# A change to a kernel

A Trainium2 kernel in raw Bass. Each change is traced through the code before it is run; then its result is given, and at the end why.

## The inputs

From the reference program:

~~~python
kernel_name = 'mk_conv_seq_d1_conv_nchw512_ab5a8a'
~~~

The reference program's inputs, by name, type and shape:

~~~text
x: float32 [8, 512, 52, 52]
L0_conv_w_off1: float32 [3, 512, 1, 1]
L0_conv_b_off1: float32 [3]
L0_conv_w1: float32 [256, 512, 1, 1]
L0_conv_b1: float32 [256]
L0_conv_g1: float32 [256]
L0_conv_bb1: float32 [256]
L0_conv_m1: float32 [256]
L0_conv_v1: float32 [256]
L0_conv_w_off2: float32 [27, 256, 3, 3]
L0_conv_b_off2: float32 [27]
L0_conv_w2: float32 [512, 256, 3, 3]
L0_conv_b2: float32 [512]
L0_conv_g2: float32 [512]
L0_conv_bb2: float32 [512]
L0_conv_m2: float32 [512]
L0_conv_v2: float32 [512]
~~~

## The kernel

This version passes the check below. Parts that the changes do not touch are left out, as marked.

~~~python
from contextlib import ExitStack
import numpy as np
import concourse.bass as bass
from concourse import mybir
N_IMAGES, C_OUT, HEIGHT, WIDTH = 8, 512, 52, 52
C_MID = C_OUT // 2
IMAGE = HEIGHT * WIDTH
P = 128
PIXELS = N_IMAGES * IMAGE
TILES = PIXELS // P
CHUNK = 13
CHUNKS = TILES // CHUNK
CHUNK_PX = CHUNK * P
TAPS = 9
PLAN = 5 * TAPS
GROUP_TILES = 4
BLOCK_PX = GROUP_TILES * P
SUPER_TILES = (GROUP_TILES,) * (TILES // GROUP_TILES - 1) + (3, 2)
FIRST_TILE = tuple(sum(SUPER_TILES[:s]) for s in range(len(SUPER_TILES)))
# ... lines 20 to 23 left out
GATHERS = 18
VALS = 3
TABLE_ROWS = PIXELS + WIDTH
EPS, SLOPE = 1e-5, 0.1
# ... lines 28 to 35 stand in the diff
TURNS = ((0, 3), (3, 4), (7, 3), (10, 3))
DY = 32
SLOTS = 8
def pixel_constants():
    g = np.arange(PIXELS)
    y, x, first = g % IMAGE // WIDTH, g % WIDTH, g // IMAGE * IMAGE + WIDTH
# ... lines 42 to 54 stand in the diff
    ALU, ACT, AX = mybir.AluOpType, mybir.ActivationFunctionType, mybir.AxisListType
    ds = bass.ds
    table1 = nc.dram_tensor("table1", [TABLE_ROWS, 2 * C_MID], f32, kind="Internal").ap()
    table2 = nc.dram_tensor("table2", [TABLE_ROWS, 2 * C_MID], f32, kind="Internal").ap()
    plan2 = nc.dram_tensor("plan2", [P, TILES + 1, PLAN], f32, kind="Internal").ap()
    KT1 = C_OUT // P
    KT2 = C_MID // P
    N1 = C_MID + 4
    N_OFF = 3 * TAPS
    SLABS = TAPS * KT2
    NORMS = 5
    with ExitStack() as ctx:
        def sb(name, shape, dt=f32):
            return ctx.enter_context(nc.sbuf_tensor(name, shape, dt))
        def sem(name):
            return ctx.enter_context(nc.semaphore(name))
        early = ctx.enter_context(ExitStack())
        def early_sb(name, shape, dt=f32):
            return early.enter_context(nc.sbuf_tensor(name, shape, dt))
# ... lines 74 to 76 left out
        val_lo = sb("val_lo", [P, VALS, KT2, BLOCK_PX], f32r)
        norm2_cols = sb("norm2_cols", [P, NORMS, KT1])
        bias2 = sb("bias2", [P, KT1])
# ... lines 80 to 87 stand in the diff
        h_stage = area_a[:, 0:CHUNK * C_MID].rearrange("p (t c) -> p t c", t=CHUNK)
        h_t = area_a[:, CHUNK * C_MID:CHUNK * C_MID + KT2 * CHUNK_PX].rearrange("p (k n) -> p k n", k=KT2)
        Q_SIZE = P + CHUNK_PX + WIDTH
        area_b = early_sb("area_b", [P, SLOTS * 4 * C_MID + Q_SIZE])
        HALF_SLABS = SLABS // 2
        w2_raw = area_b[:, 0:HALF_SLABS * C_OUT].rearrange("p (s n) -> p s n", s=HALF_SLABS)
        at = HALF_SLABS * C_OUT
# ... lines 95 to 107 stand in the diff
            nonlocal at
            at += n
            assert at <= C_SIZE, at
            return area_c[:, at - n:at]
        woff_sb = part(KT2 * TAPS * DY).rearrange("p (k x n) -> p k x n", k=KT2, x=3)
        weights1 = part(4 * TILES).rearrange("p (q t) -> p q t", q=4)
# ... lines 114 to 186 stand in the diff
                count[0] += 1
                ins.then_inc(done, 1)
                dve.wait_ge(done, count[0])
            return link, count
        def table_writes(eng, table, source, c, half, written):
            j, n = HALVES[half]
            for row, col in ((WIDTH, 0), (0, C_MID)):
                dst = table[ds(c * CHUNK_PX + row + j * P, n * P), col:col + C_MID]
                eng.dma_start(dst.rearrange("(t p) c -> p t c", p=P), source[:, j:j + n, 0:C_MID])\
                    .then_inc(written, 16)
        with ExitStack() as phase:
            def sem(name):
                return phase.enter_context(nc.semaphore(name))
# ... lines 200 to 210 left out
            table_written = [sem("table_written_a"), sem("table_written_b")]
# ... lines 212 to 216 left out
            w2_split = sem("w2_split")
            om_ready = sem("om_ready")
            gate_ready = sem("gate_ready")
# ... lines 220 to 226 stand in the diff
                      for j in range(CHUNK)]
            MOST_BACK = max(X_BACK)
# ... lines 229 to 234 left out
            def _(sp):
                sp.dma_start(w1_sb, w1.rearrange("(k p) n -> p k n", p=P)).then_inc(first_loaded, 16)
                sp.dma_start(norm1_sb, norm1.unsqueeze(0).to_broadcast([P, NORMS, C_MID]))\
                    .then_inc(first_loaded, 16)
                for c in range(CHUNKS):
                    for quarter, (j, n) in enumerate(QUARTERS):
                        if c:
                            sp.wait_ge(x_split, CHUNK * (c - 1) + j + n)
# ... lines 243 to 246 left out
                        if c == 0 and quarter == 0:
                            for dst, src in (
                                (norm2_sb, norm2.unsqueeze(0).to_broadcast([P, NORMS, C_OUT])),
# ... lines 250 to 256 stand in the diff
                                sp.dma_start(dst, src).then_inc(const_loaded, 16)
                            for k in range(KT2):
# ... lines 259 to 262 left out
            def _(pool):
                nc.gpsimd.memset(offsets1_flat[:, 0:C_MID], 0.0).then_inc(edge_cleared, 1)
# ... lines 265 to 277 left out
            def _(pe):
                pe.sem_inc(x_used, MOST_BACK)
# ... lines 280 to 292 left out
            def _(act):
                def root(norm, nth):
                    act.wait_ge(var_ready, nth)
# ... lines 296 to 303 left out
                def copy_y(c, j):
                    for half, (j0, n) in enumerate(HALVES):
                        if j == j0:
                            act.wait_ge(table_written[half], (c + 1) * 32)
                    act.wait_ge(x_used, c * CHUNK + j + 1 + MOST_BACK)
                    nc.scalar.activation(y_stage[:, j, :], y_bank(j)[:, 0:C_MID], ACT.Copy)
                    nc.scalar.activation(offsets1[:, ds(c * CHUNK + j, 1), :],
                                         y_bank(j)[:, C_MID:C_MID + 3].unsqueeze(1), ACT.Copy).then_inc(y_copied, 1)
                    for half, (j0, n) in enumerate(HALVES):
                        if j == j0 + n - 1:
                            act.wait_ge(y_copied, c * CHUNK + 6 + j0 + n)
                            table_writes(act, table1, y_stage, c, half, table_written[half])
# ... lines 316 to 322 stand in the diff
                        upper(c, j)
                        if j >= 2:
# ... lines 325 to 333 left out
                act.sem_inc(y_copied, 6)
                for half in range(2):
                    act.sem_inc(table_written[half], 32)
# ... lines 337 to 347 left out
            def _(dve):
# ... lines 349 to 393 left out
                def plan(nth):
                    tile0, n = PLANS[nth]
                    dve.wait_ge(y_copied, tile0 + n + 6)
                    steps = [0]
                    def link_in_plan(ins):
# ... lines 399 to 405 stand in the diff
                def chunk(c, first=False, last=False, slabs=()):
                    slabs = list(slabs)
# ... lines 408 to 422 left out
                chunk(CHUNKS - 1, last=True)
                plan(1)
# ... lines 425 to 435 stand in the diff
            convolved = sem("convolved")
# ... lines 437 to 480 stand in the diff
                    if t >= SLOTS:
# ... lines 482 to 647 stand in the diff
        gather2 = sb("gather2", [P, GATHERS, 4 * C_MID])
        val = sb("val", [P, VALS, GROUP_TILES, C_MID])
# ... lines 650 to 652 left out
        with ExitStack() as phase:
            def sem(name):
                return phase.enter_context(nc.semaphore(name))
# ... lines 656 to 658 left out
            gathered = [sem(f"gathered2_{s}") for s in range(GATHERS)]
            near_scaled = sem("near_scaled")
            lines_ready = sem("lines_ready")
            line_scaled = sem("line_scaled")
            sampled = sem("sampled3")
# ... lines 664 to 814 left out
                def add_far(it, r, i):
                    dve.wait_ge(near_scaled, units_to(it, r, i))
                    near = gather2[:, slot(r, i), 0:2 * C_MID]
                    nc.vector.scalar_tensor_tensor(out=near, in0=gather2[:, slot(r, i), 2 * C_MID:4 * C_MID],
                                                   scalar=weight(r, i, 1), in1=near,
                                                   op0=ALU.mult, op1=ALU.add).then_inc(lines_ready, 1)
# ... lines 821 to 862 left out
            def _(pe):
                def transpose(it, r):
                    pe.wait_ge(sampled, units_to(it, r, tiles_of(r) - 1))
                    if exists(it, r - 2):
                        pe.wait_ge(lo_ready, taps_to(it, r - 2))
                    for i in range(tiles_of(r)):
                        for kt in range(KT2):
                            last = nc.tensor.transpose(psum_val[:, r % 2, kt, i * P:(i + 1) * P],
                                                       val[:, r % VALS, i, kt * P:(kt + 1) * P], ident[:, :])
                    last.then_inc(transposed, 1)
                def multiply(it, r):
                    n, k = tiles_of(r) * P, r % TAPS
                    pe.wait_ge(lo_ready, taps_to(it, r))
                    for oc in range(KT1):
                        if k == 0 and exists(it, r - 1):
                            pe.wait_ge(evacuated, (super_of(it, r) - 1) * KT1 + oc + 1)
                        for kt in range(KT2):
                            w = k * KT2 + kt
                            for a, b in ((w2_hi, val_hi), (w2_hi, val_lo), (w2_lo, val_hi)):
                                last = nc.tensor.matmul(
# ... lines 883 to 885 left out
                        last.then_inc(multiplied, 1)
                def step(it, r):
                    if exists(it, r):
                        transpose(it, r)
# ... lines 890 to 902 stand in the diff
        "norm1": np.stack([a[n] for n in ("g1", "v1", "m1", "bb1", "b1")]),
        "w_off2": np.pad(a["w_off2"].transpose(3, 1, 2, 0), ((0, 0), (0, 0), (0, 0), (0, DY - 3 * TAPS)))
# ... lines 905 to 907 left out
        "norm2_col": np.stack([a[n] for n in ("g2", "v2", "m2", "bb2", "b2")])
        .reshape(5, C_OUT // P, P).transpose(2, 0, 1),
# ... lines 910 to 916 stand in the diff
    nc = bacc.Bacc("TRN2", target_bir_lowering=False, num_devices=1)
    args = [nc.dram_tensor(k, v.shape, mybir.dt.from_np(v.dtype), kind="ExternalInput").ap()
# ... lines 919 to 923 left out
~~~

## The check

Each version is built for the chip and then run in the instruction-level simulator with its race detector on. The run must end, and the outputs must be finite and agree with the reference within bounds. A version can fail by a data race, a semaphore race, a deadlock, NaN or inf, wrong values, a read of memory that it has not written, or a refusal by the build. The simulator fills memory that was never written with NaN and refuses most reads of bytes that still belong to an earlier tile.

## Change 1, to the kernel above

~~~diff
--- before.py
+++ after.py
@@ -28,8 +28,6 @@
 ROUND = 1.5 * 2.0**23
 HALVES = ((0, 6), (6, 7))
 QUARTERS = ((0, 3), (3, 3), (6, 3), (9, 4))
-BLOCKS = ((0, 3), (3, 3), (6, 3), (9, 2), (11, 2))
-CHUNK_ROWS = CHUNK_PX // WIDTH
 BAND_ROWS = 8
 BAND = BAND_ROWS * WIDTH
 BANDS = ((0, 4), (4, 3), (7, 3), (10, 3))
@@ -42,13 +40,16 @@
     where = np.zeros((TILES + 1, P, 3), np.float32)
     where[0, :, 2] = WIDTH
     where[1:] = np.stack([y, x, first], -1).reshape(TILES, P, 3)
-    shift = np.array([[k // 3 - 1 for k in range(TAPS)] + [k % 3 - 1 for k in range(TAPS)]], np.float32)
-    return where.transpose(1, 0, 2).copy(), shift
+    grid = np.zeros((TILES + 1, P, 2 * TAPS), np.float32)
+    for k in range(TAPS):
+        grid[1:, :, k] = (y + k // 3 - 1).reshape(TILES, P)
+        grid[1:, :, TAPS + k] = (x + k % 3 - 1).reshape(TILES, P)
+    return where.transpose(1, 0, 2).copy(), grid.transpose(1, 0, 2).copy()
 def pieces(first, count):
     end = (first // IMAGE + 1) * IMAGE
     cut = end - first if first < end < first + count else count // 2
     return [((first + o) // IMAGE, (first + o) % IMAGE, o, n) for o, n in ((0, cut), (cut, count - cut))]
-def deformable_kernel(nc, x, w1, norm1, w_off2, w2, norm2, norm2_col, b_off1, b_off2, where, shift,
+def deformable_kernel(nc, x, w1, norm1, w_off2, w2, norm2, norm2_col, b_off1, b_off2, where, grid,
                       identity, out):
     f32, f32r = mybir.dt.float32, mybir.dt.float32r
     u32, u16 = mybir.dt.uint32, mybir.dt.uint16
@@ -80,8 +81,7 @@
         ident = sb("ident", [P, P])
         boff1 = sb("boff1", [P, 3])
         boff2 = sb("boff2", [P, N_OFF])
-        shifts = sb("shifts", [P, 2 * TAPS])
-        plan_sb = early_sb("plan_sb", [P, CHUNK, PLAN])
+        plan_sb = early_sb("plan_sb", [P, CHUNK + 1, PLAN])
         area_a = early_sb("area_a", [P, KT1 * CHUNK_PX + KT1 * N1])
         x_sb = area_a[:, 0:KT1 * CHUNK_PX].rearrange("p (k n) -> p k n", k=KT1)
         w1_sb = area_a[:, KT1 * CHUNK_PX:].rearrange("p (k n) -> p k n", k=KT1)
@@ -95,13 +95,13 @@
         norm1_sb = area_b[:, at:at + NORMS * C_MID].rearrange("p (v n) -> p v n", v=NORMS)
         at += NORMS * C_MID
         norm2_sb = area_b[:, at:at + NORMS * C_OUT].rearrange("p (v n) -> p v n", v=NORMS)
-        gather1 = area_b[:, 0:SLOTS * 4 * C_MID].rearrange("p (s q c) -> p s q c", s=SLOTS, q=4)
+        gather1 = area_b[:, 0:SLOTS * 4 * C_MID].rearrange("p (s n) -> p s n", s=SLOTS)
         at = SLOTS * 4 * C_MID
-        q_sb = area_b[0:3 * DY, at:at + Q_SIZE]
+        q_sb = area_b[0:3 * DY + 1, at:at + Q_SIZE]
         X_SLOTS = 4
         x_hi, x_lo = (v[:, :, :, :].rearrange("p b k n -> p (b k n)")[:, 0:X_SLOTS * C_OUT]
                       .rearrange("p (s k n) -> p s k n", s=X_SLOTS, k=KT1) for v in (val_hi, val_lo))
-        C_SIZE = 4246
+        C_SIZE = 4265
         area_c = early_sb("area_c", [P, C_SIZE])
         at = 0
         def part(n):
@@ -114,73 +114,55 @@
         index1 = part(TILES).bitcast(u32)
         bias1 = part(C_MID)
         where_sb = part((TILES + 1) * 3).rearrange("p (t v) -> p t v", v=3)
-        om = part(CHUNK * N_OFF).rearrange("p (t n) -> p t n", t=CHUNK)
-        spot = part(CHUNK * 2 * TAPS)
-        corner = part(CHUNK * 2 * TAPS)
-        near = part(CHUNK * 2 * TAPS)
-        far = part(CHUNK * 2 * TAPS)
-        gate = part(CHUNK * TAPS)
-        fold = part(3 * DY)
+        om = part(CHUNK * TAPS * 3)
+        WIDE = (CHUNK + 1) * 2 * TAPS
+        spot = part(WIDE)
+        corner = part(WIDE)
+        hat_near = part(WIDE)
+        hat_far = part(WIDE)
+        gate = part((CHUNK + 1) * TAPS)
+        fold = part(DY)[0:3 * DY + 1, :]
+        minus_one = part(1)
+        plus_one = part(1)
         offsets1_flat = part(TILES * 3)
         zeros = part(WIDTH)
         offsets1 = offsets1_flat.rearrange("p (t v) -> p t v", t=TILES)
         psum_t = early.enter_context(nc.psum_tensor("psum_t", [P, 8 * 512], f32))
         gather_cleared = sem("gather_cleared")
-        def offsets_of(tiles, k):
-            return om.rearrange("p t n -> p (t n)")[:, 0:tiles * 3 * k].rearrange("p (t n) -> p t n", t=tiles)
-        def sample_plan(dve, link, gate_ready, om_ready, tiles, k, raw, slot, wts, rows,
-                        gate_count, base=1):
-            n = tiles * 2 * k
-            o = offsets_of(tiles, k)
+        def offsets_of(tiles):
+            return om[:, 0:tiles * 3].rearrange("p (t n) -> p t n", t=tiles)
+        def sample_plan(dve, link, gate_ready, om_ready, tiles, raw, slot, wts, rows, gate_count):
+            n = tiles * 2
+            o = offsets_of(tiles)
             def two(t):
                 return t[:, 0:n].rearrange("p (t v) -> p t v", t=tiles)
             def axis(t, a):
-                return two(t)[:, :, a * k:(a + 1) * k]
-            b_off = (boff1 if k == 1 else boff2)[:, 0:3 * k]
+                return two(t)[:, :, a:a + 1]
             yx = where_sb[:, ds(slot, tiles), 0:2]
             first = where_sb[:, ds(slot, tiles), 2:3]
-            m = gate[:, 0:tiles * k].rearrange("p (t k) -> p t k", k=k)
-            nc.vector.tensor_tensor(o, raw, b_off.unsqueeze(1).to_broadcast([P, tiles, 3 * k]), ALU.add)\
+            m = gate[:, 0:tiles].unsqueeze(2)
+            nc.vector.tensor_tensor(o, raw, boff1[:, 0:3].unsqueeze(1).to_broadcast([P, tiles, 3]), ALU.add)\
                 .then_inc(om_ready, 1)
-            dve.wait_ge(om_ready, gate_count + base)
-            if k == 1:
-                link(nc.vector.tensor_tensor(two(spot), o[:, :, 0:2], yx, ALU.add))
-            else:
-                for a in range(2):
-                    last = nc.vector.tensor_tensor(
-                        axis(spot, a), yx[:, :, a:a + 1].to_broadcast([P, tiles, k]),
-                        shifts[:, a * k:(a + 1) * k].unsqueeze(1).to_broadcast([P, tiles, k]), ALU.add)
-                link(last)
-                link(nc.vector.tensor_tensor(two(spot), o[:, :, 0:2 * k], two(spot), ALU.add))
+            dve.wait_ge(om_ready, gate_count + 1)
+            link(nc.vector.tensor_tensor(two(spot), o[:, :, 0:2], yx, ALU.add))
             link(nc.vector.tensor_scalar(two(corner), two(spot), 0.0, float(HEIGHT - 1), ALU.max, ALU.min))
             link(nc.vector.tensor_scalar(two(corner), two(corner), -0.5, ROUND, ALU.add, ALU.add))
             link(nc.vector.tensor_scalar(two(corner), two(corner), ROUND, None, ALU.subtract))
             link(nc.vector.tensor_tensor(two(spot), two(spot), two(corner), ALU.subtract))
-            link(nc.vector.tensor_scalar(two(near), two(spot), -1.0, 1.0, ALU.mult, ALU.add))
-            link(nc.vector.scalar_tensor_tensor(out=two(near), in0=two(spot), scalar=1.0, in1=two(near),
+            link(nc.vector.tensor_scalar(two(hat_near), two(spot), -1.0, 1.0, ALU.mult, ALU.add))
+            link(nc.vector.scalar_tensor_tensor(out=two(hat_near), in0=two(spot), scalar=1.0, in1=two(hat_near),
                                                 op0=ALU.add, op1=ALU.min))
-            link(nc.vector.tensor_scalar(two(far), two(spot), -1.0, 2.0, ALU.mult, ALU.add))
-            link(nc.vector.scalar_tensor_tensor(out=two(far), in0=two(far), scalar=0.0, in1=two(spot),
+            link(nc.vector.tensor_scalar(two(hat_far), two(spot), -1.0, 2.0, ALU.mult, ALU.add))
+            link(nc.vector.scalar_tensor_tensor(out=two(hat_far), in0=two(hat_far), scalar=0.0, in1=two(spot),
                                                 op0=ALU.max, op1=ALU.min))
             dve.wait_ge(gate_ready, gate_count)
-            if k == 1:
-                for t in (near, far):
-                    last = nc.vector.scalar_tensor_tensor(out=axis(t, 0), in0=axis(t, 0), scalar=0.0, in1=m,
-                                                          op0=ALU.max, op1=ALU.mult)
-                link(last)
-                for q, (ty, tx) in enumerate(((near, near), (far, near), (near, far), (far, far))):
-                    nc.vector.scalar_tensor_tensor(
-                        out=wts(q), in0=axis(tx, 1), scalar=0.0,
-                        in1=axis(ty, 0), op0=ALU.max, op1=ALU.mult)
-            else:
-                for v, t in enumerate((near, far)):
-                    nc.vector.tensor_scalar(wts(v), axis(t, 1), 0.0, None, ALU.max)
-                    nc.vector.scalar_tensor_tensor(out=wts(2 + v), in0=axis(t, 0), scalar=0.0, in1=m,
-                                                   op0=ALU.max, op1=ALU.mult)
+            for v, t in enumerate((hat_near, hat_far)):
+                nc.vector.tensor_scalar(wts(v), axis(t, 1), 0.0, None, ALU.max)
+                nc.vector.scalar_tensor_tensor(out=wts(2 + v), in0=axis(t, 0), scalar=0.0, in1=m,
+                                               op0=ALU.max, op1=ALU.mult)
             link(nc.vector.scalar_tensor_tensor(out=axis(spot, 0), in0=axis(corner, 0), scalar=float(WIDTH),
                                                 in1=axis(corner, 1), op0=ALU.mult, op1=ALU.add))
-            link(nc.vector.tensor_tensor(rows, axis(spot, 0),
-                                         first.to_broadcast([P, tiles, k]), ALU.add))
+            link(nc.vector.tensor_tensor(rows, axis(spot, 0), first, ALU.add))
         def linker(dve, done):
             count = [0]
             def link(ins):
@@ -220,7 +202,7 @@
             chain = sem("chain")
             setup = sem("setup")
             block = phase.enter_context(nc.Block())
-            CONSTS = 9
+            CONSTS = 8
             PLANS = ((0, CHUNK * TAPS), (CHUNK * TAPS, TILES - CHUNK * TAPS))
             X_SLOT = [j % X_SLOTS for j in range(CHUNK - 1)] + [2]
             X_BACK = [next(b for b in range(1, CHUNK) if X_SLOT[(j - b) % CHUNK] == X_SLOT[j])
@@ -250,7 +232,6 @@
                                 (norm2_cols[:, :, :], norm2_col),
                                 (boff1[:, :], b_off1.to_broadcast([P, 3])),
                                 (boff2[:, :], b_off2.to_broadcast([P, N_OFF])),
-                                (shifts[:, :], shift.to_broadcast([P, 2 * TAPS])),
                                 (ident[:, :], identity),
                                 (where_sb, where),
                             ):
@@ -316,7 +297,7 @@
                 def modulation(nth):
                     n = PLANS[nth][1]
                     act.wait_ge(om_ready, nth + 2)
-                    nc.scalar.activation(gate[:, 0:n].unsqueeze(2), offsets_of(n, 1)[:, :, 2:3], ACT.Sigmoid)\
+                    nc.scalar.activation(gate[:, 0:n].unsqueeze(2), offsets_of(n)[:, :, 2:3], ACT.Sigmoid)\
                         .then_inc(gate_ready, 1)
                 def chunk(c, first=False, last=False):
                     for j in range(CHUNK):
@@ -399,7 +380,7 @@
                         steps[0] += 1
                         ins.then_inc(chain, 1)
                         dve.wait_ge(chain, nth * PLAN_STEPS_1 + steps[0])
-                    sample_plan(dve, link_in_plan, gate_ready, om_ready, n, 1, offsets1[:, tile0:tile0 + n, :],
+                    sample_plan(dve, link_in_plan, gate_ready, om_ready, n, offsets1[:, tile0:tile0 + n, :],
                                 tile0 + 1, lambda q: weights1[:, q, tile0:tile0 + n].unsqueeze(2),
                                 index1[:, tile0:tile0 + n].unsqueeze(2), nth + 1)
                     assert steps[0] == PLAN_STEPS_1, steps
@@ -425,11 +406,15 @@
         with ExitStack() as phase:
             def sem(name):
                 return phase.enter_context(nc.semaphore(name))
-            fold_ready = sem("fold_ready")
-            q_cleared = sem("q_cleared")
+            h_other = phase.enter_context(nc.sbuf_tensor("h_other", [P, CHUNK, C_MID], f32))
+            grid_sb = phase.enter_context(nc.sbuf_tensor("grid_sb", [P, 2, CHUNK + 1, 2 * TAPS], f32))
+            const_ready = sem("const_ready")
+            bias_ready = sem("bias_ready")
             gathered = [sem(f"gathered1_{s}") for s in range(SLOTS)]
+            near_scaled = sem("near1_scaled")
+            lines_ready = sem("lines1_ready")
+            upper_added = sem("upper1_added")
             sampled = sem("sampled")
-            summed = sem("summed")
             h_ready = sem("h_ready")
             h_transposed = sem("h_transposed")
             h_t_ready = sem("h_t_ready")
@@ -437,44 +422,71 @@
             folded = sem("folded")
             tail_kept = sem("tail_kept")
             turned = sem("turned")
-            table_written = [sem("table2_written_a"), sem("table2_written_b")]
-            om_ready = sem("om2_ready")
+            table_written = [[sem(f"table2_written_{half}{b}") for half in "ab"] for b in range(2)]
+            grid_loaded = [sem(f"grid_loaded_{b}") for b in range(2)]
             gate_ready = sem("gate2_ready")
+            hat_half = sem("hat_half")
+            hat_ready = sem("hat_ready")
             chain = sem("chain2")
             plan_written = sem("plan_written")
             block = phase.enter_context(nc.Block())
-            def t_bank(j):
-                b = 512 * (j % 4)
-                return psum_t[:, b:b + C_MID]
-            def conv_bank(c, b):
-                at = 512 * (4 + b % 2)
+            BAND_COUNT = CHUNKS * len(BANDS)
+            DRAIN = 14
+            PLACED = 9
+            CHAIN = 7
+            def h_buf(c):
+                return h_other[:, :, :] if c % 2 else h_stage
+            def t_slot(t):
+                at = 512 * (t % 2)
+                return psum_t[:, at:at + C_MID]
+            def conv_bank(band):
+                at = 512 * (2 + band % 2)
                 return psum_t[0:3 * DY, at:at + BAND]
-            def off_bank(c):
-                at = 512 * (6 + c % 2)
-                return psum_t[:, at:at + CHUNK * DY].rearrange("p (t n) -> p t n", t=CHUNK)
+            offs = psum_t[:, 4 * 512:5 * 512].rearrange("p (t n) -> p t n", n=DY)
+            def near_bank(t):
+                at = 512 * (5 + t % 2)
+                return psum_t[:, at:at + 2 * C_MID]
+            bias_psum = psum_t[:, 7 * 512:7 * 512 + C_MID]
             def q_cols(px, n):
                 return slice(P + px, P + px + n)
-            def bands_to(c, b):
-                return c * len(BANDS) + b + 1
-            def band_pieces(c, b, dy):
+            def last_tile(band):
+                c, b = divmod(band, len(BANDS))
+                return c * CHUNK + BANDS[b][0] + BANDS[b][1] - 1
+            BAND_AT = {last_tile(band): band for band in range(BAND_COUNT)}
+            def band_pieces(band, dy):
                 pieces, first = [], 0
                 for r in range(BAND_ROWS):
-                    row = (c * CHUNK_ROWS + b * BAND_ROWS + r) % HEIGHT
+                    row = (band * BAND_ROWS + r) % HEIGHT
                     if (dy, row) in ((0, HEIGHT - 1), (2, 0)):
                         pieces += [(first, r, False), (r, r + 1, True)]
                         first = r + 1
                 return [p for p in pieces + [(first, BAND_ROWS, False)] if p[0] < p[1]]
-            def folds_to(c, b):
-                return sum(len(band_pieces(n // len(BANDS), n % len(BANDS), dy))
-                           for n in range(bands_to(c, b)) for dy in range(3))
+            def folds_to(band):
+                return sum(len(band_pieces(n, dy)) for n in range(band + 1) for dy in range(3))
+            def plan_tiles(c):
+                return CHUNK + (c == CHUNKS - 1)
+            def wide(t, tiles):
+                return t[:, 0:tiles * 2 * TAPS].rearrange("p (t v) -> p t v", t=tiles)
+            def axis(t, tiles, a):
+                return wide(t, tiles)[:, :, a * TAPS:(a + 1) * TAPS]
+            def planned(c, tiles, v):
+                return plan_sb[:, 0:tiles, v * TAPS:(v + 1) * TAPS]
             @block.sync
             def _(sp):
+                def load_grid(c):
+                    n = plan_tiles(c)
+                    sp.dma_start(grid_sb[:, c % 2, 0:n, :], grid[:, c * CHUNK:c * CHUNK + n, :])\
+                        .then_inc(grid_loaded[c % 2], 16)
+                load_grid(0)
+                load_grid(1)
                 for c in range(CHUNKS):
-                    sp.wait_ge(chain, (c + 1) * PLAN_STEPS_2)
-                    sp.dma_start(plan2[:, c * CHUNK:(c + 1) * CHUNK, :], plan_sb[:, :, :]).then_inc(plan_written, 16)
-                sp.wait_ge(chain, (CHUNKS + 1) * PLAN_STEPS_2)
-                sp.dma_start(plan2[:, TILES:TILES + 1, :], plan_sb[:, 0:1, :]).then_inc(plan_written, 16)
-                sp.wait_ge(plan_written, (CHUNKS + 1) * 16)
+                    n = plan_tiles(c)
+                    sp.wait_ge(chain, (c + 1) * (CHAIN + 1))
+                    sp.wait_ge(hat_ready, c + 1)
+                    sp.dma_start(plan2[:, c * CHUNK:c * CHUNK + n, :], plan_sb[:, 0:n, :]).then_inc(plan_written, 16)
+                    if c + 2 < CHUNKS:
+                        load_grid(c + 2)
+                sp.wait_ge(plan_written, CHUNKS * 16)
             @block.gpsimd
             def _(pool):
                 for t in range(TILES):
@@ -482,166 +494,232 @@
                         pool.wait_ge(sampled, t + 1 - SLOTS)
                     pool.sem_inc(gather_cleared, 1)
                     nc.gpsimd.indirect_dma_start(
-                        gather1[:, t % SLOTS, :, :].rearrange("p q c -> p (q c)"), None,
+                        gather1[:, t % SLOTS, :], None,
                         table1, bass.IndirectOffsetOnAxis(ap=index1[:, t:t + 1], axis=0))\
                         .then_inc(gathered[t % SLOTS], 16)
             @block.tensor
             def _(pe):
-                def transpose_h(c, b):
-                    j0, n = BANDS[b]
-                    for j in range(j0, j0 + n):
-                        t = c * CHUNK + j
-                        pe.wait_ge(h_ready, t + 1)
-                        if t >= 4:
-                            pe.wait_ge(h_t_ready, t - 3)
-                        for kt in range(KT2):
-                            last = nc.tensor.transpose(t_bank(t)[:, kt * P:(kt + 1) * P],
-                                                       h_stage[:, j, kt * P:(kt + 1) * P], ident[:, :])
-                        last.then_inc(h_transposed, 1)
-                def convolve(c, b):
-                    j0, n = BANDS[b]
-                    pe.wait_ge(h_t_ready, c * CHUNK + j0 + n)
-                    if bands_to(c, b) > 2:
-                        pe.wait_ge(folded, folds_to(c, b - 2) if b >= 2 else folds_to(c - 1, b + 2))
-                    out_rows = conv_bank(c, b).rearrange("p (r x) -> p r x", x=WIDTH)
-                    for dx in (1, 0, 2):
-                        to, at, w = max(1 - dx, 0), max(dx - 1, 0), WIDTH - abs(dx - 1)
-                        for kt in range(KT2):
-                            h_rows = h_t[:, kt, b * BAND:(b + 1) * BAND].rearrange("p (r x) -> p r x", x=WIDTH)
-                            last = nc.tensor.matmul(out_rows[:, :, to:to + w], woff_sb[:, kt, dx, :],
-                                                    h_rows[:, :, at:at + w],
-                                                    start=(dx == 1 and kt == 0), stop=(dx == 2 and kt == KT2 - 1))
-                    last.then_inc(convolved, 1)
-                def turn(c, first, n):
+                def transpose_h(t):
+                    c, j = divmod(t, CHUNK)
+                    pe.wait_ge(h_ready, t + 1)
+                    if t >= 2:
+                        pe.wait_ge(h_t_ready, t - 1)
+                    for kt in range(KT2):
+                        last = nc.tensor.transpose(t_slot(t)[:, kt * P:(kt + 1) * P],
+                                                   h_buf(c)[:, j, kt * P:(kt + 1) * P], ident[:, :])
+                    last.then_inc(h_transposed, 1)
+                def convolve(band, nth):
+                    dx = (1, 0, 2)[nth]
+                    if nth == 0:
+                        pe.wait_ge(h_t_ready, last_tile(band) + 1)
+                        if band >= 2:
+                            pe.wait_ge(folded, folds_to(band - 2))
+                    out_rows = conv_bank(band).rearrange("p (r x) -> p r x", x=WIDTH)
+                    to, at, w = max(1 - dx, 0), max(dx - 1, 0), WIDTH - abs(dx - 1)
+                    b = band % len(BANDS)
+                    for kt in range(KT2):
+                        h_rows = h_t[:, kt, b * BAND:(b + 1) * BAND].rearrange("p (r x) -> p r x", x=WIDTH)
+                        last = nc.tensor.matmul(out_rows[:, :, to:to + w], woff_sb[:, kt, dx, :],
+                                                h_rows[:, :, at:at + w],
+                                                start=(nth == 0 and kt == 0), stop=(nth == 2 and kt == KT2 - 1))
+                    if nth == 2:
+                        last.then_inc(convolved, 1)
+                def turn(band):
+                    c, b = divmod(band, len(BANDS))
+                    first, n = TURNS[b]
+                    if band == BAND_COUNT - 1:
+                        n += 1
+                    pe.wait_ge(folded, folds_to(band))
+                    if b == 0 and c:
+                        pe.wait_ge(tail_kept, c)
+                        pe.wait_ge(chain, (c - 1) * (CHAIN + 1) + 1)
+                        pe.wait_ge(gate_ready, c)
                     for i in range(first, first + n):
-                        last = nc.tensor.matmul(off_bank(c if i < CHUNK else c + 1)[:, i % CHUNK, 0:N_OFF],
-                                                q_sb[:, q_cols((i - 1) * P, P)], fold[0:3 * DY, 0:N_OFF],
-                                                start=True, stop=True)
+                        last = nc.tensor.matmul(offs[:, i, 0:N_OFF], q_sb[:, q_cols((i - 1) * P, P)],
+                                                fold[:, 0:N_OFF], start=True, stop=True)
                     last.then_inc(turned, 1)
-                def turn_band(c, b):
-                    pe.wait_ge(folded, folds_to(c, b))
-                    if b == 0:
-                        pe.wait_ge(tail_kept, c + 1)
-                        if c >= 2:
-                            pe.wait_ge(om_ready, c - 1)
-                    turn(c, *TURNS[b])
-                pe.wait_ge(fold_ready, 1)
-                pe.wait_ge(q_cleared, 1)
-                for c in range(CHUNKS):
-                    for b in range(len(BANDS)):
-                        transpose_h(c, b)
-                        if b:
-                            turn_band(c, b - 1)
-                        elif c:
-                            turn_band(c - 1, len(BANDS) - 1)
-                        convolve(c, b)
-                turn_band(CHUNKS - 1, len(BANDS) - 1)
-                pe.wait_ge(om_ready, CHUNKS - 1)
-                turn(CHUNKS - 1, CHUNK, 1)
+                pe.wait_ge(const_ready, 1)
+                for t in range(TILES + DRAIN):
+                    if t < TILES:
+                        transpose_h(t)
+                    for nth in range(3):
+                        if t - 3 - nth in BAND_AT:
+                            convolve(BAND_AT[t - 3 - nth], nth)
+                    if t - PLACED in BAND_AT:
+                        turn(BAND_AT[t - PLACED])
             @block.scalar
             def _(act):
-                def copy_h_t(c, b):
-                    j0, n = BANDS[b]
-                    for j in range(j0, j0 + n):
-                        t = c * CHUNK + j
-                        act.wait_ge(h_transposed, t + 1)
-                        if c:
-                            act.wait_ge(convolved, bands_to(c - 1, min((j + 1) * P - 1, CHUNK_PX - 1) // BAND))
-                        nc.scalar.activation(h_t[:, :, j * P:(j + 1) * P],
-                                             t_bank(t).rearrange("p (k n) -> p k n", k=KT2),
-                                             ACT.Copy).then_inc(h_t_ready, 1)
-                def fold_band(c, b):
-                    act.wait_ge(convolved, bands_to(c, b))
-                    if b == 0:
-                        act.wait_ge(tail_kept, c + 1)
+                def near(t):
+                    act.wait_ge(gathered[t % SLOTS], (t // SLOTS + 1) * 16)
+                    if t >= 2:
+                        act.wait_ge(lines_ready, t - 1)
+                    nc.scalar.activation(near_bank(t), gather1[:, t % SLOTS, 0:2 * C_MID], ACT.Identity,
+                                         scale=weights1[:, 0, t:t + 1]).then_inc(near_scaled, 1)
+                def copy_h_t(t):
+                    c, j = divmod(t, CHUNK)
+                    act.wait_ge(h_transposed, t + 1)
+                    if c:
+                        act.wait_ge(convolved, (c - 1) * len(BANDS) + ((j + 1) * P - 1) // BAND + 1)
+                    nc.scalar.activation(h_t[:, :, j * P:(j + 1) * P],
+                                         t_slot(t).rearrange("p (k n) -> p k n", k=KT2),
+                                         ACT.Copy).then_inc(h_t_ready, 1)
+                def fold_band(band, dy):
+                    act.wait_ge(convolved, band + 1)
+                    c, b = divmod(band, len(BANDS))
+                    if b == 0 and c:
+                        act.wait_ge(tail_kept, c)
+                    rows = slice(dy * DY, (dy + 1) * DY)
+                    for r0, r1, outside in band_pieces(band, dy):
+                        n = (r1 - r0) * WIDTH
+                        to = q_sb[rows, q_cols(b * BAND + (r0 + 1 - dy) * WIDTH, n)]
+                        source = zeros[rows, 0:n] if outside else conv_bank(band)[rows, r0 * WIDTH:r1 * WIDTH]
+                        nc.scalar.activation(to, source, ACT.Copy).then_inc(folded, 1)
+                def keep_tail(c):
+                    act.wait_ge(folded, folds_to((c + 1) * len(BANDS) - 1))
+                    nc.scalar.activation(q_sb[0:3 * DY, q_cols(-P, P + WIDTH)],
+                                         q_sb[0:3 * DY, q_cols(CHUNK_PX - P, P + WIDTH)],
+                                         ACT.Copy).then_inc(tail_kept, 1)
+                def modulation(c):
+                    n = plan_tiles(c)
+                    act.wait_ge(turned, (c + 1) * len(BANDS))
+                    if c:
+                        act.wait_ge(chain, c * (CHAIN + 1))
+                    nc.scalar.activation(gate[:, 0:n * TAPS].rearrange("p (t k) -> p t k", k=TAPS),
+                                         offs[:, 0:n, 2 * TAPS:N_OFF], ACT.Sigmoid).then_inc(gate_ready, 1)
+                def hats(c):
+                    n = plan_tiles(c)
+                    act.wait_ge(chain, c * (CHAIN + 1) + 5)
+                    if c:
+                        act.wait_ge(plan_written, c * 16)
+                    nc.scalar.activation(wide(hat_near, n), wide(spot, n), ACT.Abs).then_inc(hat_half, 1)
+                    nc.scalar.activation(wide(hat_far, n), wide(spot, n), ACT.Abs,
+                                         bias=minus_one[:, 0:1]).then_inc(hat_half, 1)
+                    for v, hat in enumerate((hat_near, hat_far)):
+                        act.wait_ge(hat_half, 2 * c + v + 1)
+                        nc.scalar.activation(planned(c, n, v), axis(hat, n, 1), ACT.Relu,
+                                             scale=-1.0, bias=plus_one[:, 0:1])
+                        last = nc.scalar.activation(axis(hat, n, 0), axis(hat, n, 0), ACT.Relu,
+                                                    scale=-1.0, bias=plus_one[:, 0:1])
+                    last.then_inc(hat_ready, 1)
+                nc.scalar.activation(bias_psum, bias1, ACT.Copy).then_inc(bias_ready, 1)
+                act.wait_ge(const_ready, 1)
+                near(0)
+                for t in range(TILES + DRAIN):
+                    if t + 1 < TILES:
+                        near(t + 1)
+                    if 0 <= t - 2 < TILES:
+                        copy_h_t(t - 2)
                     for dy in range(3):
-                        rows = slice(dy * DY, (dy + 1) * DY)
-                        for r0, r1, outside in band_pieces(c, b, dy):
-                            n = (r1 - r0) * WIDTH
-                            to = q_sb[rows, q_cols(b * BAND + (r0 + 1 - dy) * WIDTH, n)]
-                            source = zeros[rows, 0:n] if outside else conv_bank(c, b)[rows, r0 * WIDTH:r1 * WIDTH]
-                            nc.scalar.activation(to, source, ACT.Copy).then_inc(folded, 1)
-                def keep_tail(c):
-                    act.wait_ge(folded, folds_to(c, len(BANDS) - 1))
-                    nc.scalar.activation(q_sb[:, q_cols(-P, P + WIDTH)], q_sb[:, q_cols(CHUNK_PX - P, P + WIDTH)],
-                                         ACT.Copy).then_inc(tail_kept, 1)
-                def modulation(count, tiles):
-                    act.wait_ge(om_ready, count)
-                    nc.scalar.activation(gate[:, 0:tiles * TAPS].rearrange("p (t k) -> p t k", k=TAPS),
-                                         om[:, 0:tiles, 2 * TAPS:], ACT.Sigmoid).then_inc(gate_ready, 1)
-                act.wait_ge(q_cleared, 1)
-                act.sem_inc(tail_kept, 1)
-                for c in range(CHUNKS):
-                    for b in range(len(BANDS)):
-                        copy_h_t(c, b)
-                        if b:
-                            fold_band(c, b - 1)
-                        elif c:
-                            fold_band(c - 1, len(BANDS) - 1)
+                        if t - 7 - dy in BAND_AT:
+                            fold_band(BAND_AT[t - 7 - dy], dy)
+                    c, j = divmod(t, CHUNK)
+                    if 1 <= c < CHUNKS:
+                        if j == 9:
                             keep_tail(c - 1)
-                        for half, (j0, n) in enumerate(HALVES):
-                            if BANDS[b][0] < j0 + n <= BANDS[b][0] + BANDS[b][1]:
-                                act.wait_ge(h_ready, c * CHUNK + j0 + n)
-                                table_writes(act, table2, h_stage, c, half, table_written[half])
-                        if b == 1 and c:
-                            modulation(c, CHUNK)
-                fold_band(CHUNKS - 1, len(BANDS) - 1)
-                modulation(CHUNKS, CHUNK)
-                act.wait_ge(gate_ready, CHUNKS)
-                modulation(CHUNKS + 1, 1)
-                for half in range(2):
-                    act.wait_ge(table_written[half], CHUNKS * 32)
+                        if j == 10:
+                            modulation(c - 1)
+                        if j == 12:
+                            hats(c - 1)
+                    for half, (j0, n) in enumerate(HALVES):
+                        end = t - 1 - (j0 + n)
+                        if end >= 0 and end % CHUNK == 0 and end // CHUNK < CHUNKS:
+                            act.wait_ge(h_ready, end + j0 + n)
+                            table_writes(act, table2, h_buf(end // CHUNK), end // CHUNK, half,
+                                         table_written[end // CHUNK % 2][half])
+                modulation(CHUNKS - 1)
+                hats(CHUNKS - 1)
+                for buffer in range(2):
+                    for half in range(2):
+                        act.wait_ge(table_written[buffer][half], len(range(buffer, CHUNKS, 2)) * 32)
             @block.vector
             def _(dve):
                 for dy in range(3):
                     rows = slice(dy * DY, (dy + 1) * DY)
-                    last = nc.vector.tensor_copy(fold[rows, 0:DY], ident[rows, dy * DY:(dy + 1) * DY])
-                last.then_inc(fold_ready, 1)
+                    nc.vector.tensor_copy(fold[rows, 0:DY], ident[rows, dy * DY:(dy + 1) * DY])
+                nc.vector.tensor_copy(fold[3 * DY:3 * DY + 1, 0:N_OFF], boff2[3 * DY:3 * DY + 1, :])
                 nc.vector.memset(zeros, 0.0)
-                nc.vector.memset(q_sb, 0.0).then_inc(q_cleared, 1)
-                def sample_h(c, b):
-                    j0, n = BLOCKS[b]
+                nc.vector.memset(minus_one, -1.0)
+                nc.vector.memset(plus_one, 1.0)
+                nc.vector.memset(q_sb[0:3 * DY, :], 0.0)
+                nc.vector.memset(q_sb[3 * DY:3 * DY + 1, :], 1.0).then_inc(const_ready, 1)
+                dve.wait_ge(bias_ready, 1)
+                def add_far(t):
+                    dve.wait_ge(near_scaled, t + 1)
+                    nc.vector.scalar_tensor_tensor(
+                        out=gather1[:, t % SLOTS, 0:2 * C_MID], in0=gather1[:, t % SLOTS, 2 * C_MID:4 * C_MID],
+                        scalar=weights1[:, 1, t:t + 1], in1=near_bank(t), op0=ALU.mult, op1=ALU.add)\
+                        .then_inc(lines_ready, 1)
+                def add_upper(t):
+                    c, j = divmod(t, CHUNK)
                     for half in range(2):
-                        if j0 == HALVES[half][0] and c:
-                            dve.wait_ge(table_written[half], c * 32)
-                            dve.wait_ge(h_transposed, (c - 1) * CHUNK + HALVES[half][0] + HALVES[half][1])
-                    for q in range(4):
-                        for j in range(j0, j0 + n):
-                            t = c * CHUNK + j
-                            if q == 0:
-                                dve.wait_ge(gathered[t % SLOTS], (t // SLOTS + 1) * 16)
-                            else:
-                                dve.wait_ge(summed, 3 * (c * CHUNK + j0) + (q - 1) * n + j - j0 + 1)
-                            v = h_stage[:, j, :]
-                            ins = nc.vector.scalar_tensor_tensor(
-                                out=v, in0=gather1[:, t % SLOTS, q, :], scalar=weights1[:, q, t:t + 1],
-                                in1=bias1 if q == 0 else v, op0=ALU.mult, op1=ALU.add)
-                            ins.then_inc(sampled if q == 3 else summed, 1)
-                    for j in range(j0, j0 + n):
-                        dve.wait_ge(sampled, c * CHUNK + j + 1)
-                        v = h_stage[:, j, :]
-                        nc.vector.scalar_tensor_tensor(out=v, in0=v, scalar=SLOPE, in1=v, op0=ALU.mult,
-                                                       op1=ALU.max).then_inc(h_ready, 1)
-                def plan_chunk(c, tiles):
+                        if j == HALVES[half][0] and c >= 2:
+                            dve.wait_ge(table_written[c % 2][half], c // 2 * 32)
+                            dve.wait_ge(h_transposed, (c - 2) * CHUNK + HALVES[half][0] + HALVES[half][1])
+                    dve.wait_ge(lines_ready, t + 1)
+                    nc.vector.scalar_tensor_tensor(
+                        out=h_buf(c)[:, j, :], in0=gather1[:, t % SLOTS, 0:C_MID],
+                        scalar=weights1[:, 2, t:t + 1], in1=bias_psum, op0=ALU.mult, op1=ALU.add)\
+                        .then_inc(upper_added, 1)
+                def add_lower(t):
+                    dve.wait_ge(upper_added, t + 1)
+                    v = h_buf(t // CHUNK)[:, t % CHUNK, :]
+                    nc.vector.scalar_tensor_tensor(
+                        out=v, in0=gather1[:, t % SLOTS, C_MID:2 * C_MID],
+                        scalar=weights1[:, 3, t:t + 1], in1=v, op0=ALU.mult, op1=ALU.add)\
+                        .then_inc(sampled, 1)
+                def activate(t):
+                    c, j = divmod(t, CHUNK)
+                    dve.wait_ge(sampled, t + 1)
+                    v = h_buf(c)[:, j, :]
+                    nc.vector.scalar_tensor_tensor(out=v, in0=v, scalar=SLOPE, in1=v,
+                                                   op0=ALU.mult, op1=ALU.max).then_inc(h_ready, 1)
+                def link(ins, nth):
+                    ins.then_inc(chain, 1)
+                    dve.wait_ge(chain, nth)
+                def place(c):
+                    n, at = plan_tiles(c), c * (CHAIN + 1)
+                    s, k = wide(spot, n), wide(corner, n)
+                    dve.wait_ge(gate_ready, c + 1)
+                    dve.wait_ge(grid_loaded[c % 2], (c // 2 + 1) * 16)
                     if c:
+                        dve.wait_ge(hat_ready, c)
                         dve.wait_ge(plan_written, c * 16)
-                    dve.wait_ge(turned, min((c + 1) * len(BANDS), CHUNKS * len(BANDS) + 1))
-                    steps = [0]
-                    def link_in_chunk(ins):
-                        steps[0] += 1
-                        ins.then_inc(chain, 1)
-                        dve.wait_ge(chain, c * PLAN_STEPS_2 + steps[0])
-                    sample_plan(dve, link_in_chunk, gate_ready, om_ready, tiles, TAPS, off_bank(c)[:, 0:tiles, 0:N_OFF],
-                                c * CHUNK, lambda q: plan_sb[:, 0:tiles, q * TAPS:(q + 1) * TAPS],
-                                plan_sb[:, 0:tiles, 4 * TAPS:PLAN].bitcast(u32), c + 1, base=0)
-                    assert steps[0] == PLAN_STEPS_2, steps
-                for c in range(CHUNKS):
-                    for b in range(len(BLOCKS)):
-                        sample_h(c, b)
-                        if b == 2 and c:
-                            plan_chunk(c - 1, CHUNK)
-                plan_chunk(CHUNKS - 1, CHUNK)
-                plan_chunk(CHUNKS, 1)
+                    link(nc.vector.tensor_tensor(s, offs[:, 0:n, 0:2 * TAPS], grid_sb[:, c % 2, 0:n, :], ALU.add), at + 1)
+                    link(nc.vector.tensor_scalar(k, s, 0.0, float(HEIGHT - 1), ALU.max, ALU.min), at + 2)
+                    link(nc.vector.tensor_scalar(k, k, -0.5, ROUND, ALU.add, ALU.add), at + 3)
+                    link(nc.vector.tensor_scalar(k, k, ROUND, None, ALU.subtract), at + 4)
+                    link(nc.vector.tensor_tensor(s, s, k, ALU.subtract), at + 5)
+                    link(nc.vector.scalar_tensor_tensor(out=axis(corner, n, 0), in0=axis(corner, n, 0),
+                                                        scalar=float(WIDTH), in1=axis(corner, n, 1),
+                                                        op0=ALU.mult, op1=ALU.add), at + 6)
+                    nc.vector.tensor_tensor(planned(c, n, 4).bitcast(u32), axis(corner, n, 0),
+                                            where_sb[:, c * CHUNK:c * CHUNK + n, 2:3].to_broadcast([P, n, TAPS]),
+                                            ALU.add).then_inc(chain, 1)
+                def modulate(c):
+                    n = plan_tiles(c)
+                    m = gate[:, 0:n * TAPS].rearrange("p (t k) -> p t k", k=TAPS)
+                    dve.wait_ge(hat_ready, c + 1)
+                    for v, hat in enumerate((hat_near, hat_far)):
+                        last = nc.vector.tensor_tensor(planned(c, n, 2 + v), axis(hat, n, 0), m, ALU.mult)
+                    last.then_inc(chain, 1)
+                for t in range(TILES + 1):
+                    if t < TILES:
+                        add_far(t)
+                    if t:
+                        add_lower(t - 1)
+                    if t < TILES:
+                        add_upper(t)
+                    if t:
+                        activate(t - 1)
+                    c, j = divmod(t, CHUNK)
+                    if j == 11 and c:
+                        place(c - 1)
+                    if j == 1 and c >= 2:
+                        modulate(c - 2)
+                for c in (CHUNKS - 2, CHUNKS - 1):
+                    if c == CHUNKS - 1:
+                        place(c)
+                    modulate(c)
         early.close()
         psum_acc = ctx.enter_context(nc.psum_tensor("psum_acc", [P, KT1, BLOCK_PX], f32))
         psum_val = ctx.enter_context(nc.psum_tensor("psum_val", [P, 2, KT2, BLOCK_PX], f32))
@@ -890,13 +968,12 @@
                     if exists(it, r - 2):
                         multiply(it, r - 2)
                 position(pe, step, after=2)
-PLAN_STEPS_1 = 12
-PLAN_STEPS_2 = 12
+PLAN_STEPS_1 = 11
 def kernel(**inputs):
     import concourse.bacc as bacc
     from concourse.bass_utils import run_bass_kernel_spmd as run
     a = {k.removeprefix("L0_conv_"): np.asarray(v) for k, v in inputs.items()}
-    where, shift = pixel_constants()
+    where, grid = pixel_constants()
     arrays = {
         "x": a["x"].reshape(N_IMAGES, C_OUT, IMAGE),
         "w1": np.pad(np.concatenate([a["w1"][:, :, 0, 0], a["w_off1"][:, :, 0, 0]]), ((0, 1), (0, 0))).T,
@@ -910,7 +987,7 @@
         "b_off1": a["b_off1"].reshape(1, 3),
         "b_off2": a["b_off2"].reshape(1, 3 * TAPS),
         "where": where,
-        "shift": shift,
+        "grid": grid,
         "identity": np.eye(P, dtype=np.float32),
     }
     arrays = {k: np.ascontiguousarray(v) for k, v in arrays.items()}
~~~

### Trace

1. Hunks in order:
 - `BLOCKS` and `CHUNK_ROWS` go. The host builds `grid` [P,170,18] instead of `shift`, and the `shifts` tile goes.
 - `plan_sb` grows to 14 tiles, `gather1` is flattened, `q_sb` and `fold` take 97 partitions, and `area_c` is re-cut.
 - `sample_plan` serves only phase 1 with factored weights; `CONSTS` is 8 and `PLAN_STEPS_1` is 11.
 - Phase 2 is rewritten: `h_other`, `grid_sb`, a new PSUM bank map, tile-stepped PE/ACT/DVE loops, and semaphores `near1_scaled`, `lines1_ready`, `upper1_added`, `hat_half`, `hat_ready`, `grid_loaded`.

2. Does `area_c` fit `C_SIZE = 4265`? TILES is 169. Sum: 576+676+169+256+510 = 2187; om 351 gives 2538; four of 252 give 3546; gate 126 gives 3672; fold 32, then 1+1, give 3706; offsets 507 and zeros 52 give 4265. This is exact. Phase 1 needs 351 of om, 234 of 252 in spot and 117 of 126 in gate.

3. SBUF in phase 2: `h_other` is 13312 B and `grid_sb` 2016 B, new. The full total cannot be formed, because lines 74-76 are left out. With two 36864 B weight tiles and `val_hi` assumed there, the sum is near 204900 B, against about 212992 B usable by the Trainium skill's SBUF page. No printed line shows an overflow.

4. Phase 1 weights. Table row r holds (pixel r-52, pixel r), so one gather from row r gives q0 (y,x), q1 (y+1,x), q2 (y,x+1), q3 (y+1,x+1). `near` scales columns 0:512 by w0 (near x), `add_far` adds 512:1024 times w1 (far x), upper uses w2 (near y times gate), and lower w3. The new `wts(v)`, `wts(2 + v)` match. Links: spot 1, corner 3, spot 1, near 2, far 2, row 1, index 1, making 11, equal to the assert. `om_ready` still waits nth+2. One constant DMA is removed, so 9 becomes 8.

5. PSUM map: banks 0-1 transposes, 2-3 convolution, 4 `offs` (14*32 = 448 columns), 5-6 `near_bank`, 7 bias. Bank t%2: PE waits `h_t_ready` t-1, which is the copy of t-2. Conv: `folds_to(band - 2)`. Near: `near(t)` waits `lines_ready` t-1, so `add_far(t-2)` has read that bank. `bias_psum` is written once, before `bias_ready`. Each DVE instruction has one PSUM input at most. Convolution's three dx groups are spread over steps, yet only nth 0 starts the group, and no other start flag touches that bank before nth 2.

6. Bank 4: could `turn` overwrite unread offsets? Turn of (c,0) waits chain (c-1)*8+1, which is the first instruction of place(c-1), and `gate_ready` c, which is modulation(c-1). Place itself waits `gate_ready`, so ACT and DVE reads are serial too.

7. Does `chain` count right? place adds 7, modulate 1. place(0) is at t=24, modulate(0) at 27, place(1) at 37, modulate(1) at 40. At the end: modulate(10) at 157, place(11) at 167, then modulate(11), place(12), modulate(12). Targets at+1 to at+6 and (c+1)*8 follow that order.

8. Plan buffers. hats(c) waits chain c*8+5, so spot is final and modulate(c-1) has read the hats. `plan_written` c*16 guards planned 0 and 1; the same wait in place guards 4, and 2 and 3 follow it. spot is rewritten only after `hat_ready` c. gate is rewritten only after chain c*8. SP waits both chain and `hat_ready`. relu(1-|s|) and relu(1-|s-1|) equal the old expressions. `minus_one` and `plus_one` are set before `const_ready`.

9. Bias row: q row 96 is 1.0 and fold row 96 is `boff2`; both start at partition 96, a quadrant boundary. fold columns 27:32 of that row are unwritten but `turn` reads only 0:27. `keep_tail` covers rows 0:96 only.

10. Can `keep_tail(c-1)` overwrite q pixels -128..52 while turn(c-1,0) still reads -128..256? The ACT list shows no `turned` wait there. But it follows folds of (c-1,3), which waited `convolved` for that band; PE issued it at 13(c-1)+17, after the turn at 13(c-1)+12. The Trainium skill's tensor page says matmuls complete in program order, so the turn is finished.

11. fold(c,0) writes -52..468, while turn(c-1,3), issued just after convolve(c,0) in step 13c+8, reads 1152..1536: disjoint. fold(c,1) writes 364..884 after a later convolution. fold(c,2) touches 780..1300 after convolved at PE step 13c+14. Closed. The last turn reads i=13, pixels 1536..1664; dy=2 rows above 1612 keep the memset zero, right for the image's last row.

12. Gather slots: the pool waits `sampled` t-7, and add_lower(t-8) is the last read of the slot. h buffers: for c=2, `table_written[0][half]` 32 and `h_transposed` 6 or 13; c=12 asks 192, six earlier writes of 32. Final waits are 7*32 and 6*32. Grid: `load_grid(c + 2)` follows place(c) through chain; last slice 156..170 fits 170.

13. Deadlock? PE step t needs DVE step t+1 (`h_ready`), which needs ACT step t (`near(t+1)`), which is issued before `copy_h_t(t-2)` needing PE step t-2. `add_far(t)` and activate need nothing later. ACT fold at last+7 needs PE last+5. PE convolve of band 2 at step 12 needs the ACT fold in step 12. hats(c-1) at ACT 13c+12 needs DVE 13c+11, which needs modulation at ACT 13c+10, which needs PE 13c+8. Final folds and turn fall at 177, below 183. No cycle.

14. h_t reuse: `copy_h_t` for j=3 waits for band 1 (511//416), j=12 for band 3, the last readers. Same-engine reads after writes in DVE (`lines_ready`, `upper_added`, `sampled`) and ACT (`hat_half`, `folded`) all wait.

15. No fault was found. The riskiest access is the `q_sb` tail overwrite, closed by `convolved` on the in-order tensor queue. Residual risk lies in unseen allocation and in names used by left-out lines. The forecast is a pass.

Verdict before the run: it passes the check (chance of passing: 85 in 100).

### Result

The version passed the check. It also gave the right result on a Trainium2 chip.

## Why change 1 passed

A near version failed with a data race:

~~~text
PsumBankConflict: PSUM bank conflict (core 0): PE WRITE(psum_t) and the earlier Activation READ(psum_t) both use PSUM bank 0, partitions 0-31, and nothing orders them: the earlier instruction is Activation instruction #571 and engine PE is only synchronized with Activation instructions through #568.
Prior Instruction I-3551 : ACT Activation wait:S[h_transposed]>=1 out=[dt.float32@area_a_set+3328:[[7696, 128], [1664, 2], [1, 128]]] in=[dt.float32@psum_t_set:[[4096, 128], [1, 256]], 0, 1, 0] func=ActivationFunctionType.Copy  update:S[h_t_ready]++1
[cut]
~~~

From that version to this one (the hunks that bear on the fault; 7 others are left out):

~~~diff
--- before.py
+++ after.py
@@ -438,7 +438,6 @@
                 return h_other[:, :, :] if c % 2 else h_stage
             def t_slot(t):
-                at = C_MID * (t % 3)
+                at = 512 * (t % 2)
                 return psum_t[:, at:at + C_MID]
-            bias_psum = psum_t[:, 3 * C_MID:4 * C_MID]
             def conv_bank(band):
                 at = 512 * (2 + band % 2)
@@ -446,6 +445,7 @@
             offs = psum_t[:, 4 * 512:5 * 512].rearrange("p (t n) -> p t n", n=DY)
             def near_bank(t):
-                at = 512 * (5 + t % 3)
+                at = 512 * (5 + t % 2)
                 return psum_t[:, at:at + 2 * C_MID]
+            bias_psum = psum_t[:, 7 * 512:7 * 512 + C_MID]
             def q_cols(px, n):
                 return slice(P + px, P + px + n)
@@ -503,6 +503,6 @@
                     c, j = divmod(t, CHUNK)
                     pe.wait_ge(h_ready, t + 1)
-                    if t >= 3:
-                        pe.wait_ge(h_t_ready, t - 2)
+                    if t >= 2:
+                        pe.wait_ge(h_t_ready, t - 1)
                     for kt in range(KT2):
                         last = nc.tensor.transpose(t_slot(t)[:, kt * P:(kt + 1) * P],
~~~

The easiest place to break was the PSUM layout of the new pipeline, where PE transposes run beside ACT copies. `at = 512 * (t % 2)` gives each transpose slot a whole bank. `pe.wait_ge(h_t_ready, t - 1)` lets tile t write only after the copy of tile t-2, the last reader of that bank.

The near version used `C_MID * (t % 3)`. A slot is 256 fp32 wide and a bank 512, so slots 0 and 1 both lay in bank 0. The ACT read in the message waits `S[h_transposed]>=1` and reads 256 columns from the start of `psum_t`, which is `copy_h_t(0)`. The PE write is likely the transpose of tile 1: it had no `h_t_ready` wait, while tile 3 already waited for 1. The bytes differ, the bank does not.

That version also kept `bias_psum` in columns 768 to 1023, the upper half of bank 1, beside slot 2. DVE reads of the bias could then meet PE writes there (not run). `bias_psum` now has bank 7 alone, with `near_bank` on banks 5 and 6.

The deciding rule is in the message and in the Trainium skill's PSUM page: two engines must be ordered per bank and 32-partition quadrant, whatever addresses they touch.

The trace in hindsight. The forecast was right. Step 5 decided it: it lists whole banks for transposes, convolution, offsets, near lines and bias, and closes bank t%2 with `h_t_ready` t-1, the copy of t-2. Step 15 named the `q_sb` tail overwrite as the riskiest access; the near run shows a conflict at the transpose bank instead, which step 5 had closed. Step 3 rested on left-out lines for the weight tiles and `val_hi`; the accepted build settles that doubt about space, and the passing run settles the names used by left-out lines.

To carry over. When a change re-cuts PSUM among engines that run ahead of each other, divide each slot's offset by 512 fp32 and check that the writer waits for every other engine's last access to that whole bank, not only to the same columns.
